# Decoder layer: attention, context adjacency mixing and routed expert feed-forward

A Trainium2 kernel in raw Bass, and a series of changes to it. Each change is traced through the code, then its result is given.

Every engine runs its own instruction stream; the attention and routing part follows one list, `STEPS`, whose stages each engine maps to its own functions. PSUM is divided into the areas `gen`, `proj`, `unit` (two halves used in turn) and `out`; `AREAS` lists the contents of each in order, and `nth` gives a name's index there, from which `filled` takes the count it waits for on `full` and `emptied` the one on `free`. The sync engine loads expert weights into a ring of `RP` slots, the first `RA` of them in `ring` and `ring_dn` and the others in `ring2`, and writes the results out. After `STEPS`, the tensor, scalar and vector engines run the experts in bundles as a staggered pipeline, with rows passing through `slot_dram` and `z_dram`. Semaphores alone order work between engines.

## The inputs

The reference program's inputs, by name, type and shape:

~~~text
x: float32 [4, 256, 256]
ctx_512: float32 [4, 256, 64]
L0_attn_Wqkv: float32 [768, 256]
L0_attn_Wout: float32 [256, 256]
L0_xattn_Wq: float32 [64, 64]
L0_xattn_Wk: float32 [64, 64]
L0_xattn_gamma_raw: float32 []
L0_ffn_gate_w: float32 [256, 64]
L0_ffn_bias: float32 [64]
L0_ffn_w_gate: float32 [64, 256, 96]
L0_ffn_w_up: float32 [64, 256, 96]
L0_ffn_w_down: float32 [64, 96, 256]
L0_ffn_ws_gate: float32 [256, 96]
L0_ffn_ws_up: float32 [256, 96]
L0_ffn_ws_down: float32 [96, 256]
~~~

## The kernel

This version passes the check below. Parts that the changes do not touch are left out, as marked.

~~~python
from contextlib import ExitStack
import numpy as np
import concourse.bass as bass
from concourse import mybir
F32 = mybir.dt.float32
BF16 = mybir.dt.bfloat16
I32 = mybir.dt.int32
ALU = mybir.AluOpType
ACT = mybir.ActivationFunctionType
AX = mybir.AxisListType.X
P = 128
B, S, E = 4, 256, 256
T = B * S
NT = T // P
TPB = S // P
H, D = 16, 16
DC = 64
HC = 4
TOPA = max(1, int(S * 0.3))
NE, KE, FF = 64, 6, 96
NG, KG = 8, 4
CAP = 2 * (2 * 128 * KE // NE)
CP = 64
SCALE = 2.5
NP = NE // 2
EPG = 8
PPG = EPG // 2
NSM = NE // EPG
GROUPS = ((0, 2), (2, 4), (4, 6), (6, 8))
NG2 = len(GROUPS)
RA = 8
RP = 22
ROW = 3 * E // 2
SLOTS = NE * CAP
FAR = 16384
NX = 4
BUNDLES = [(0,), (1,)] + [(p, p + 1) for p in range(2, NP - 2, 2)] + [(NP - 2,), (NP - 1,)]
NB = len(BUNDLES)
HOME = [n for n, pairs in enumerate(BUNDLES) for _ in pairs]
NY = 8
NZ = 8
PIECES = [(t, slice(0, E)) for t in range(NT - 1)] + [(NT - 1, slice(0, E // 2)), (NT - 1, slice(E // 2, E))]
NQ = 4
NS = NP - NQ
WARM_IN, WARM = 10, 30
EPS = 1e-5
NEG = -1e30
TERMS_Q = (0, 0, 0, 1, 1, 2)
TERMS_K = (0, 1, 2, 0, 1, 0)
KT = len(TERMS_Q) * D
HPC = P // D
STEPS = [(step[:-1] if step[0] not in "FGZK" else step[0], int(step[-1] if step[0] not in "FGZK" else step[1:])) for step in """
    X00 A1a0 X10 A1b0 X20 A1a1 MT0 A1c0 F13 A2a0 X21 A1b1 F1 A2b0 X30 F7 A2c0 A1c1 F5 A2d0 A1a2 F1 A1d0 A1b2 A2a1 A2b1
    A1d1 F9 X31 A1a3 F9 U00 F1 U10 F4 A2c1 U20 F1 A2d1 A1c2 A2a2 A1b3 U30 A2b2 U40 U50 MS0 A1d2 F9 ME0 MT1 A2c2 F5 A1c3
    F13 A2d2 D1a0 U01 A2a3 U11 F3 U21 F5 U31 F2 W0 U41 F4 A2b3 U51 F1 ME1 MS1 F5 MT2 D1b0 F4 D1c0 A2c3 F1 A2d3 U02 F1
    A1d3 D1d0 F12 U12 F1 D1e0 U22 D1a1 F1 U32 D20 V0 D1a2 U42 U52 D3a0 ME2 MS2 F3 MT3 F5 D1b1 D1c1 D3b0 F2 U03 G16 D1d1
    U13 D1e1 U23 G6 U33 D21 U43 P0 G1 U53 MS3 G3 Z3 G6 Z3 ME3 MT4 D1b2 D3a1 D1c2 F6 U04 D1d2 U14 Z2 G9 F7 R0 D3b1 R1 G9
    U24 G3 D1e2 U34 Z2 G8 U44 Z1 P1 Z1 D22 F2 U54 G15 ME4 Z2 K15 D3a2 D3b2 Z1 F1 G10 F2 Z1 F1 Z3 K6 MS4 G2 K3 Z5 D1a3 R2
    F3 K2 Z5 G6 D1b3 D1c3 P2 G14 F3 K2 D1d3 F1 G13 F1 D1e3 F1 K7 Z2 D23 K12 Z2 F1 D3a3 F1 D3b3 R3 Z3 K14 G1 F2 G1
""".split()]
S_UNITS = [("S", 0, 0), ("S", 0, 1), ("S", 1, 0), ("S", 1, 1), ("S", 1, 2), ("S", 1, 3)]
T_UNITS = [("T", 1, 0), ("T", 0, 0), ("T", 0, 1), ("T", 1, 1), ("T", 0, 2), ("T", 0, 3)]
AREAS = {"gen": [], "proj": [], "unit": [], "out": []}
USES = {"A1b": ("gen", "xnT"), "A1d": ("gen", "v"), "D1a": ("gen", "aT"), "D1d": ("gen", "onT"), "D1e": ("gen", "att"),
        "D3a": ("gen", "x3T"), "D3b": ("gen", "lg"), "X0": ("proj", "QT"), "X1": ("unit", "KT"), "X2": ("unit", "sim"), "A1c": ("proj", "qk"), "D1b": ("proj", "otok"),
        "P": ("gen", "pos"), "W": ("gen", "gm")}
NORMS = []
for _st, _b in STEPS:
    if (_st, _b) == ("D1e", B - 1):
        AREAS["unit"].append(("att", _b))
    elif _st in USES:
        AREAS[USES[_st][0]].append((USES[_st][1], _b))
    NORMS += {"A1a": [("ln1", _b)], "D1e": [("ln2", _b)], "D2": [("ln3", _b)]}.get(_st, [])
    if _st == "MT" and _b >= 1:
        AREAS["gen"] += [("mT", _b - 1)]
        AREAS["out"] += [(0, _b - 1), (1, _b - 1)]
    if _st[0] == "U":
        _n = int(_st[1])
        AREAS["unit"] += [(T_UNITS[_n], _b - 1)] * (_b >= 1) + [(S_UNITS[_n], _b)] * (_b < B)
AREAS["unit"] += [("sg", 0), ("sg", 1), ("sd", 0)]
AREAS["gen"] += [("pos", NG2 - 1), ("x3S", B - 1)]
AREAS["proj"] += [("sd", 1)]
def nth(area, name):
    return AREAS[area].index(name)
def decoder_kernel(nc, x, cosT, sinT, ctxT, wxT, wqkvT, woT, gamma, gate_w, bias, w_gu, w_dn, ws_gu, ws_dn, out):
    slot_dram = nc.dram_tensor("slot_rows", [SLOTS, ROW], F32, kind="Internal").ap()
    z_dram = nc.dram_tensor("expert_rows", [T * 8, E], F32, kind="Internal").ap()
    with ExitStack() as ctx:
        def sb(name, shape, dt=F32):
            return ctx.enter_context(nc.sbuf_tensor(name, shape, dt))
        def pb(name, shape):
            return ctx.enter_context(nc.psum_tensor(name, shape, F32))
        def sem(name):
            return ctx.enter_context(nc.semaphore(name))
# ... lines 95 to 115 left out
        keep = sb("keep", [P, 4, NE])
        mv = sb("mv", [P, 3, TPB, 2])
        st6 = sb("st6", [P, TPB, 6])
        rstd = sb("rstd", [P, 3, TPB])
        srs = sb("srs", [P, TPB])
        gam = sb("gam", [P, 4])
# ... lines 122 to 127 left out
        ARENA = 31744
# ... lines 129 to 142 left out
        AT = "attention"
# ... lines 144 to 179 left out
        MO = "moe"
# ... lines 181 to 261 left out
        def filled(eng, area, name):
            eng.wait_ge(full[area], nth(area, name) + 1)
        def emptied(eng, area, name):
            n = nth(area, name)
            if area == "unit":
                eng.wait_ge(free["unit"][n % 2], n // 2 + 1)
            else:
                eng.wait_ge(free[area], n + 1)
        def unit_free(name):
            return free["unit"][nth("unit", name) % 2]
        def unit_at(name):
            return unit[:, nth("unit", name) % 2, :]
        def gate_up_weights(p):
            s = p % RP
            if s < RA:
                return ring[:, s].rearrange("p e c g f -> p e c (g f)")
            return ring2[:, s - RA, 0:8 * FF].rearrange("p (e c n) -> p e c n", e=2, c=2)
        def down_weights(p):
            s = p % RP
            return ring_dn[:, s] if s < RA else ring2[:, s - RA, 8 * FF:].rearrange("p (e n) -> p e n", e=2)
        def probs_at(key):
            return prob[:, T_UNITS.index(key), :]
        def slot_half(eng, g, e):
            src = slot_dram[(2 * g + e) * PPG * CAP:(2 * g + e + 1) * PPG * CAP].rearrange("(s q) w -> s (q w)", q=PPG)
            eng.dma_start(xg[CP * e:CP * e + CAP, g % NX].rearrange("p q w -> p (q w)"), src).then_inc(slots_in[g % NX], 16)
        block = ctx.enter_context(nc.Block())
        @block.sync
        def _(sp):
# ... lines 290 to 295 left out
            sp.dma_start(sinb, sinT).then_inc(rope_in, 16)
            sp.dma_start(gam[:, 0:1], gamma.to_broadcast((P, 1))).then_inc(gamma_in, 16)
            for b in range(1, B):
                sp.dma_start(res[:, TPB * b:TPB * b + TPB, :], xv[:, TPB * b:TPB * b + TPB, :]).then_inc(x_in[b], 16)
            sp.dma_start(wo, woT.rearrange("(c p) n -> p c n", p=P)).then_inc(wo_in, 16)
            sp.dma_start(gatew[:, :, :], gate_w.rearrange("(c p) n -> p c n", p=P)).then_inc(moe_in, 16)
            sp.dma_start(wsgu[:, :, :], ws_gu.rearrange("(c p) n -> p c n", p=P)).then_inc(moe_in, 16)
            sp.dma_start(wsdn[:, :], ws_dn).then_inc(moe_in, 16)
            sp.dma_start(biasb[:, :], bias.to_broadcast((P, NE))).then_inc(moe_in, 16)
            def ring_fill(p):
                sp.dma_start(gate_up_weights(p).rearrange("p e c n -> p (e c n)"), w_gu[p]).then_inc(ring_in[p % RP], 16)
                sp.dma_start(down_weights(p)[0:FF].rearrange("p e n -> p (e n)"), w_dn[p]).then_inc(ring_in[p % RP], 16)
            def stack(b, j):
                sp.wait_ge((part0, part1, part2)[j], b + 1)
                for a, dst, terms in ((0, qst, TERMS_Q), (1, kst, TERMS_K)):
                    src = parts[b % 2][:, j, 2 * a:2 * a + 2, :].rearrange("p c s -> p (c s)")
                    for n, term in enumerate(terms):
                        if term == j:
                            to = dst[b % 3][n * D:(n + 1) * D].rearrange("p (g c) s -> p g (c s)", c=2)
                            sp.dma_start(to, src).then_inc(stack_in[b], 16)
            later = {("A2d", 1): range(0, 1), ("A2d", 2): range(1, RA - 6), ("D3a", 1): range(RA - 6, RA + 5), ("D3a", 3): range(RA + 5, RP)}
            for stage, b in STEPS:
                if stage == "A2d":
                    if b >= 3:
                        filled(sp, "unit", (T_UNITS[-1], b - 3))
                    for j in range(3):
                        stack(b, j)
                    if b == B - 1:
                        sp.wait_ge(zero_ready, 1)
                        sp.dma_start(slot_dram.rearrange("(a p) w -> p a w", p=P), blank[:, :].unsqueeze(1).broadcast_to((P, SLOTS // P, ROW))).then_inc(blank_out, 16)
                        zv = z_dram.rearrange("(t p k) n -> t p k n", p=P, k=8)
                        for t in range(NT):
                            sp.dma_start(zv[t, :, 0:KE, :], zero[:, :].unsqueeze(1).broadcast_to((P, KE, E))).then_inc(z_zeroed, 16)
                if (stage, b) == ("D3a", 1):
                    filled(sp, "unit", (T_UNITS[-1], 2))
                    sp.wait_ge(adj_row, B)
                if (stage, b) == ("D3a", B - 1):
                    sp.wait_ge(mixed, TPB)
                for p in later.get((stage, b), ()):
                    ring_fill(p)
            for k in range(KE):
                sp.wait_ge(placed[k], 16 * NT)
            for g in range(NX):
                slot_half(sp, g, 0)
            for p in range(NP - RP):
                sp.wait_ge(y_full, HOME[p] + 1)
                ring_fill(p + RP)
            for s in range(NY):
                sp.wait_ge(scattered[s], 16 * len(range(s, NS, NY)))
            zv = z_dram.rearrange("(t p k) n -> t p k n", p=P, k=8)
            ov = out.rearrange("(t p) e -> t p e", p=P)
            def rows_in(i):
                t, cols = PIECES[i]
                sp.dma_start(zin[:, i % NZ, :, cols], zv[t, :, 0:KE, cols]).then_inc(z_in[i % NZ], 16)
            for i in range(NZ):
                rows_in(i)
            for i, (t, cols) in enumerate(PIECES):
                sp.wait_ge(fin_ready, i + 1)
                sp.dma_start(ov[t, :, cols], fin[:, i % NZ, cols]).then_inc(out_done[i % NZ], 16)
                if i + NZ < len(PIECES):
                    rows_in(i + NZ)
            for s in range(NZ):
                sp.wait_ge(out_done[s], 16 * len(range(s, len(PIECES), NZ)))
        @block.tensor
        def _(pe):
            mm = nc.tensor.matmul
            def claim(area, name):
                n = nth(area, name)
                if area == "unit":
                    if n >= 2:
# ... lines 366 to 368 left out
            def context_projection(m):
                area, name, to = (("proj", ("QT", 0), proj), ("unit", ("KT", 0), unit_at(("KT", 0))))[m]
                claim(area, name)
                if m == 0:
                    pe.wait_ge(pads_ready, 1)
                    pe.wait_ge(ctx_in, 32)
                for n in range(2):
                    last = mm(to[:, n * 512:(n + 1) * 512], wx[:, m, :], ctxs[:, n * 512:(n + 1) * 512], start=True, stop=True)
                last.then_inc(full[area], 1)
# ... lines 378 to 405 left out
            def project_v(b):
                claim("gen", ("v", b))
                for t in range(TPB):
                    for c in range(2):
                        last = mm(gen[:, t * E:(t + 1) * E], xnT[:, b % 2, c, t * P:(t + 1) * P], wqkv[:, c, 2 * E:3 * E], start=(c == 0), stop=(c == 1))
                last.then_inc(full["gen"], 1)
# ... lines 412 to 448 left out
            def shifts_turned(b):
# ... lines 450 to 455 left out
                else:
                    pe.wait_ge(const_ready, 1)
            def units(n):
                def step(b):
                    if n == 0 and b >= 1:
                        emptied(pe, "gen", ("mT", b - 1))
                    if n == 0 and b < B:
                        pe.wait_ge(stack_in[b], 16 * 2 * len(TERMS_Q))
                    if b >= 1:
                        t_unit(b - 1, T_UNITS[n])
                    if b < B:
                        s_unit(b, S_UNITS[n])
                    if b >= 1 and n >= 3:
                        pv(b - 1, n - 3)
                return step
            def last_outputs(b):
                if b >= 1:
                    pv(b - 1, 3)
# ... lines 474 to 494 left out
            def project_last(b):
# ... lines 496 to 500 left out
                for t in range(TPB):
                    for c in range(2):
                        last = mm(to[t], onT[:, c, t * P:(t + 1) * P], wo[:, c, :], start=False, stop=(c == 1))
                    last.then_inc(full["unit"] if t else att_tile, 1)
            def project_out(b):
                if b == B - 1:
# ... lines 507 to 514 left out
                last.then_inc(full["gen"], 1)
            def center_gates(_):
                claim("gen", ("gm", 0))
                pe.wait_ge(average_ready, 1)
# ... lines 519 to 522 left out
            def transpose_rows(b):
                claim("gen", ("x3T", b))
                for t in range(TPB):
                    pe.wait_ge(mixed, t + 1)
                    for c in range(2):
                        last = nc.tensor.transpose(gen[:, (2 * c + t) * P:(2 * c + t + 1) * P], res[:, TPB * b + t, c * P:(c + 1) * P], identf[:, :])
                last.then_inc(full["gen"], 1)
            def transpose_x3(b, name="x3T"):
                claim("gen", (name, b))
                pe.wait_ge(x3_ready, b + 1)
                for c in range(2):
                    for t in range(TPB):
                        last = nc.tensor.transpose(gen[:, (2 * c + t) * P:(2 * c + t + 1) * P], x3[:, TPB * b + t, c * P:(c + 1) * P], identf[:, :])
                last.then_inc(full["gen"], 1)
            def router(b):
                claim("gen", ("lg", b))
                emptied(pe, "gen", ("x3T", b))
# ... lines 540 to 548 left out
            def shared_in(n):
                claim("unit", ("sg", n))
                emptied(pe, "gen", ("x3S" if n else "x3T", 2 * n + 1))
                for g in range(2):
                    for c in range(2):
                        last = mm(unit_at(("sg", n))[0:FF, g * 512:(g + 1) * 512], wsgu[:, c, g * FF:(g + 1) * FF], x3T[:, c, n * 512:(n + 1) * 512], start=(c == 0), stop=(c == 1))
                last.then_inc(full["unit"], 1)
            def shared_out(n):
# ... lines 557 to 562 left out
                last.then_inc(full[area], 1)
            def positions(n):
                claim("gen", ("pos", n))
                pe.wait_ge(sel_ready, n + 1)
                pe.wait_ge(order_ready, 1)
                pe.wait_ge(pick_ready, 1)
                sf = selb.rearrange("p t e -> p (t e)")
                t0, t1 = GROUPS[n]
                for j in range(t1):
                    last = mm(gen[:, t0 * NE:t1 * NE], ones[:, :] if j else tri[:, :], sf[:, (NT - 1 - j + t0) * NE:(NT - 1 - j + t1) * NE], start=(j == 0), stop=(j == t1 - 1))
                last.then_inc(full["gen"], 1)
            def keep_clock(n, area=proj):
                for _ in range(n):
                    mm(area[:, 0:384], ones[:, :], ones[:, :].unsqueeze(1).broadcast_to((P, 3, P)), start=True, stop=True)
# ... lines 577 to 591 left out
                if n >= 2:
                    pe.wait_ge(hid_ready, n - 1)
                for j, p in enumerate(BUNDLES[n]):
                    pe.wait_ge(ring_in[p % RP], 32 * (p // RP + 1))
                    at = (n % 2) * 512 + j * E
                    for c in range(2):
                        for e in range(2):
                            last = mm(unit[CP * e:CP * e + CP, 1, at:at + 2 * FF], xgT[:, n % 2, j, c, CP * e:CP * (e + 1)],
                                      gate_up_weights(p)[:, e, c], start=(c == 0), stop=(c == 1), tile_position=(0, CP * e))
                last.then_inc(gu_full, 1)
            def hidden(n):
                pe.wait_ge(hid_ready, n + 1)
                if n >= 1:
                    pe.wait_ge(ht_free, n)
                for j, _ in enumerate(BUNDLES[n]):
                    last = nc.tensor.transpose(outp[0:FF, j * P:(j + 1) * P], hid[:, n % 2, j, :], identf[:, :])
                last.then_inc(ht_full, 1)
            def down(n):
                pe.wait_ge(ht_free, n + 1)
                if n >= 2:
                    pe.wait_ge(y_free, BUNDLES[n - 2][-1] + 1)
                for j, p in enumerate(BUNDLES[n]):
                    at = (n % 2) * 512 + j * E
                    for e in range(2):
                        last = mm(proj[CP * e:CP * e + CP, at:at + E], hidT[0:FF, n % 2, j, CP * e:CP * (e + 1)],
                                  down_weights(p)[0:FF, e, :], start=True, stop=True, tile_position=(0, CP * e))
                last.then_inc(y_full, 1)
            run = {"X0": lambda b: context_projection(0), "X1": lambda b: context_projection(1), "X2": similarity,
                   "A1b": transpose_norm, "A1c": project_qk, "A1d": project_v, "MT": shifts_turned, "ME": last_outputs,
                   "D1a": adjacency_turned, "D1b": heads_by_token, "D1d": heads_by_dim, "D1e": project_out,
                   "W": center_gates, "K": lambda n: keep_clock(n, unit[:, 1 - nth("unit", ("att", B - 1)) % 2, :]), "D3a": lambda b: transpose_rows(b) if b == B - 1 else transpose_x3(b), "D3b": router, "P": positions, **{f"U{n}": units(n) for n in range(6)}}
            pe.wait_ge(ones_ready, 1)
            keep_clock(WARM_IN)
            for stage, b in STEPS:
                if stage in run:
                    run[stage](b)
            positions(NG2 - 1)
            transpose_x3(B - 1, "x3S")
            shared_in(0)
            shared_in(1)
            shared_out(0)
            shared_out(1)
            emptied(pe, "unit", ("sd", 0))
            emptied(pe, "unit", ("sg", 1))
            pe.wait_ge(placed[KE - 3], 16 * NT)
            keep_clock(WARM, outp)
            emptied(pe, "proj", ("sd", 1))
            for n in range(NB + 3):
                if n < NB:
                    tokens_in(n)
                if 0 <= n - 1 < NB:
                    gate_up(n - 1)
                if 0 <= n - 3 < NB:
                    down(n - 3)
                if 0 <= n - 2 < NB:
                    hidden(n - 2)
            pe.wait_ge(hot_ready, NQ)
            pe.wait_ge(xt_free, NB)
            pe.wait_ge(hid_ready, NB)
            pe.wait_ge(ht_free, NB)
            pe.wait_ge(y_free, NP)
            for t in range(NT):
                to = tail_area[t][:, 0:E]
                mm(to, identf[:, :], res[:, t, :], start=True, stop=False)
                for q in range(NQ):
                    last = mm(to, hot[:, q, t * P:(t + 1) * P], yrow[:, (NS + q) % NY, :], start=False, stop=(q == NQ - 1))
                last.then_inc(last_full, 1)
        @block.scalar
        def _(sc):
            steps = [0]
            act_fn = nc.scalar.activation
            def link(ins):
                steps[0] += 1
                ins.then_inc(act_step, 1)
                sc.wait_ge(act_step, steps[0])
            def copy_queries():
                filled(sc, "proj", ("QT", 0))
                nc.scalar.copy(cq, proj[:, :]).then_inc(free["proj"], 1)
            def similarity(u):
                of = unit_at(("sim", u))
                for h in range(2):
                    if u == 0 and h == 0:
                        sc.wait_ge(sim_first, 1)
                    else:
                        filled(sc, "unit", ("sim", u))
                    t = 4 * u + TPB * h
                    nc.scalar.copy(simS[:, t:t + TPB, :].rearrange("p t s -> p (t s)"), of[:, TPB * S * h:TPB * S * (h + 1)]).then_inc(sim_ready, 1)
            def gates(u):
                if u == 0:
                    sc.wait_ge(gamma_in, 16)
                    act_fn(gam[:, 1:2], gam[:, 0:1], ACT.Sigmoid).then_inc(gamma_sig, 1)
                act_fn(adj[:, 4 * u:4 * u + 4, :].rearrange("p t s -> p (t s)"), unit_at(("sim", u)), ACT.Sigmoid,
                       scale=1.0 / (HC * (DC // HC) ** 0.5)).then_inc(unit_free(("sim", u)), 1)
            def spread(dst, src, kind, b):
                k = int(kind[2]) - 1
                sc.wait_ge(norm_ready, NORMS.index((kind, b)) + 1)
                for t in range(TPB):
                    ins = act_fn(dst[:, t, :], src[:, t, :], ACT.Identity, bias=shift[:, k, t:t + 1], scale=rstd[:, k, t:t + 1])
                return ins
            def rows_of(b):
                return res[:, TPB * b:TPB * b + TPB, :]
            def norm1(b):
                if b >= 2:
                    filled(sc, "gen", ("xnT", b - 2))
                spread(xn[:, b % 2], rows_of(b), "ln1", b).then_inc(xn_ready, 1)
            def weigh_adjacency(b):
                emptied(sc, "gen", ("aT", b))
                for t in range(TPB):
                    ins = act_fn(mix[:, t, :], adj[:, TPB * b + t, :], ACT.Copy, scale=gam[:, 3:4])
                ins.then_inc(spread_ready, 1)
# ... lines 702 to 710 left out
            def moe_input(b):
                spread(x3[:, TPB * b:TPB * b + TPB, :], rows_of(b), "ln3", b).then_inc(x3_ready, 1)
            def norm_dims(b):
                filled(sc, "gen", ("xnT", b))
                nc.scalar.copy(xnT[:, b % 2].rearrange("p c s -> p (c s)"), gen[:, :]).then_inc(free["gen"], 1)
# ... lines 716 to 722 left out
            def first_part(b):
                sc.wait_ge(roped, b + 1)
                if b >= 2:
                    sc.wait_ge(stack_in[b - 2], 16 * 2 * len(TERMS_Q))
                nc.scalar.copy(parts[b % 2][:, 0], qkc).then_inc(part0, 1)
            def second_part(b):
                sc.wait_ge(rest_ready, b + 1)
                nc.scalar.copy(parts[b % 2][:, 1], qkc).then_inc(part1, 1)
            def head_outputs(b, half):
                filled(sc, "out", (half, b))
                if b >= 1:
                    filled(sc, "proj", ("otok", b - 1))
                nc.scalar.copy(oT[:, 2 * half:2 * half + 2, :].rearrange("p g s -> p (g s)"), outp[:, :]).then_inc(free["out"], 1)
            def exponentials(n):
                def step(m):
                    if m == 0:
                        return
# ... lines 740 to 750 left out
            def last_outputs(m):
                if m >= 1:
                    head_outputs(m - 1, 1)
                if m == B:
                    act_fn(gam[:, 0:1], gam[:, 1:2], ACT.Sigmoid)
            def output_dims(b):
                filled(sc, "gen", ("onT", b))
                nc.scalar.copy(onT.rearrange("p c s -> p (c s)"), gen[:, :]).then_inc(free["gen"], 1)
                if b == B - 1:
                    weigh_adjacency(b)
            def x3_dims(b, name="x3T"):
                if b < B - 1:
                    moe_input(b)
                filled(sc, "gen", (name, b))
                nc.scalar.copy(x3T[:, :, b * S:(b + 1) * S], gen[:, :].rearrange("p (c s) -> p c s", c=2)).then_inc(free["gen"], 1)
# ... lines 766 to 776 left out
            def shared_silu(n):
                filled(sc, "unit", ("sg", n))
                act_fn(ssh[0:FF, n * 512:(n + 1) * 512], unit_at(("sg", n))[0:FF, 0:512], ACT.Silu).then_inc(sh_act, 1)
# ... lines 780 to 819 left out
        def _(gp):
            steps = [0]
            def link(ins):
                steps[0] += 1
                ins.then_inc(pool_step, 1)
                gp.wait_ge(pool_step, steps[0])
# ... lines 826 to 831 left out
            def inverse_root(kind, b):
# ... lines 833 to 837 left out
                if b == B - 1 and kind != "ln1":
                    link(pool.tensor_scalar(srs[:, :], mv[:, k, :, 1], EPS, None, ALU.add))
                    pool.tensor_tensor(rstd[:, k, :], srs[:, :], cexp[:, 0:1].broadcast_to((P, TPB)), ALU.pow).then_inc(norm_ready, 1)
                    gp.wait_ge(norm_ready, n + 1)
                    if kind == "ln3":
                        link(pool.tensor_scalar(nmean[:, :], mv[:, k, :, 0], -1.0, None, ALU.mult))
                        pool.tensor_tensor(shift[:, k, :], nmean[:, :], rstd[:, k, :], ALU.mult).then_inc(last_shift, 1)
                    return
                pool.tensor_scalar(nmean[:, :], mv[:, k, :, 0], -1.0, None, ALU.mult)
                link(pool.tensor_scalar(srs[:, :], mv[:, k, :, 1], EPS, None, ALU.add))
                link(pool.tensor_tensor(rstd[:, k, :], srs[:, :], cexp[:, 0:1].broadcast_to((P, TPB)), ALU.pow))
                if kind == "ln2":
                    link(pool.tensor_scalar(rstd[:, k, :], rstd[:, k, :], gam[:, 2:3], None, ALU.mult))
                    link(pool.tensor_scalar(grow[:, :], rstd[:, k, :], 1.0, None, ALU.add))
                pool.tensor_tensor(shift[:, k, :], nmean[:, :], rstd[:, k, :], ALU.mult).then_inc(norm_ready, 1)
                gp.wait_ge(norm_ready, n + 1)
            def constants():
# ... lines 855 to 872 left out
            def gamma_constants():
                gp.wait_ge(gamma_sig, 1)
                link(pool.tensor_scalar(gam[:, 2:3], gam[:, 1:2], -1.0, 1.0, ALU.mult, ALU.add))
                pool.tensor_scalar(gam[:, 3:4], gam[:, 1:2], 0.5, None, ALU.mult).then_inc(gamma_ready, 1)
                gp.wait_ge(gamma_ready, 1)
                link(pool.memset(blank[:, :], 0.0))
# ... lines 879 to 888 left out
            def times_sin(b):
                if b == 0:
                    return
                gp.wait_ge(shuffled, b)
                pool.tensor_tensor(qks, qks, sinb.unsqueeze(1).broadcast_to((P, 4, S)), ALU.mult).then_inc(sin_done, 1)
            def rope_sum(b):
                if b >= 1:
                    gp.wait_ge(sin_done, b + 1)
                    emptied(gp, "proj", ("qk", b))
                    pool.tensor_tensor(qkc, qkc, qks, ALU.add).then_inc(roped, 1)
            def first_rest(b):
                if b >= 1:
                    gp.wait_ge(part0, b + 1)
                    pool.tensor_tensor(qkc, qkc, parts[b % 2][:, 0], ALU.subtract).then_inc(rest_ready, 1)
            def third_part(b):
                if b >= 1:
                    gp.wait_ge(part1, b + 1)
                    pool.tensor_tensor(parts[b % 2][:, 2], qkc, parts[b % 2][:, 1], ALU.subtract).then_inc(part2, 1)
                if b == 1:
                    gamma_constants()
                if b == 2:
                    moe_constants()
            def shift_parts(b):
# ... lines 912 to 919 left out
                link(pool.tensor_copy(nmp[:, :, H:2 * H], nmr))
                pool.tensor_tensor(nmp[:, :, 2 * H:3 * H], nmr, nmp[:, :, H:2 * H], ALU.subtract).then_inc(shift_ready, 1)
            def routing_constants(_):
                filled(gp, "gen", ("v", B - 1))
# ... lines 924 to 961 left out
            def scatter(p):
                gp.wait_ge(y_free, p + 1)
                pool.indirect_dma_start(out=z_dram, out_offset=bass.IndirectOffsetOnAxis(ap=rowi[:, p:p + 1], axis=0),
                                        in_=yrow[:, p % NY, :], in_offset=None, bounds_check=last_row,
                                        oob_is_err=False).then_inc(scattered[p % NY], 16)
# ... lines 967 to 972 left out
        def _(ve):
            steps = [0]
            v = nc.vector
            def mark(ins):
                steps[0] += 1
                ins.then_inc(dve_step, 1)
                return steps[0]
            def need(n):
                ve.wait_ge(dve_step, n)
            def link(ins):
                need(mark(ins))
# ... lines 984 to 1014 left out
            def fill(n):
                for _ in range(n):
                    at_tile[0] = max(at_tile[0], next(filler))
            def stats(kind, b, src):
                k = int(kind[2]) - 1
                if NORMS.index((kind, b)):
                    ve.wait_ge(var_ready, NORMS.index((kind, b)))
                ends = [mark(v.bn_stats(st6[:, t, :], src[:, t, :])) for t in range(TPB)]
                if kind == "ln1" and b:
                    ve.wait_ge(xn_ready, b)
                if kind == "ln3" and b:
                    ve.wait_ge(x3_ready, b)
                for t in range(TPB):
                    need(ends[t])
                    ins = v.bn_aggr(mv[:, k, t, :], st6[:, t, :])
                ins.then_inc(var_ready, 1)
            def pads():
                v.memset(ones[:, :], 1.0).then_inc(ones_ready, 1)
                v.memset(ctxs[DC:P, :], 0.0)
                v.memset(wx[DC:P, :, :], 0.0)
                v.memset(wx[0:DC, :, DC:P], 0.0).then_inc(pads_ready, 1)
            def copy_keys():
                filled(ve, "unit", ("KT", 0))
                v.tensor_copy(ck, unit_at(("KT", 0))).then_inc(unit_free(("KT", 0)), 1)
            def rows_of(b):
                return res[:, TPB * b:TPB * b + TPB, :]
            def adj_of(b):
                return adj[:, TPB * b:TPB * b + TPB, :]
            def norm1_stats(b):
                ve.wait_ge(x_in[b], 16)
                stats("ln1", b, rows_of(b))
            def rope_products(b):
# ... lines 1047 to 1054 left out
                else:
                    ins.then_inc(shuffled, 1)
                v.tensor_tensor(qkc, pv, cosb.unsqueeze(1).broadcast_to((P, 4, S)), ALU.mult).then_inc(free["proj"], 1)
                if b == 0:
                    need(done)
                    v.tensor_tensor(qks, qks, sinb.unsqueeze(1).broadcast_to((P, 4, S)), ALU.mult).then_inc(sin_done, 1)
            def rope_sum(b):
                if b >= 1:
                    return
                ve.wait_ge(sin_done, b + 1)
                emptied(ve, "proj", ("qk", b))
                v.tensor_tensor(qkc, qkc, qks, ALU.add).then_inc(roped, 1)
            def first_rest(b):
                if b == 0:
                    ve.wait_ge(part0, 1)
                    v.tensor_tensor(qkc, qkc, parts[0][:, 0], ALU.subtract).then_inc(rest_ready, 1)
            def third_part(b):
                if b == 0:
                    ve.wait_ge(part1, 1)
                    v.tensor_tensor(parts[0][:, 2], qkc, parts[0][:, 1], ALU.subtract).then_inc(part2, 1)
            def shifts_turned(b):
                if b >= 1:
                    filled(ve, "gen", ("mT", b - 1))
                    if b >= 2:
                        filled(ve, "unit", (T_UNITS[-1], b - 2))
                    v.tensor_copy(nmT, genb[:, 0:S]).then_inc(free["gen"], 1)
            def maxima(i):
                def step(b):
                    if b == B:
                        return
# ... lines 1085 to 1089 left out
                    v.tensor_reduce(nmax[:, t, c * u:c * u + c], unit_at((key, b)).rearrange("p (h k) -> p h k", k=n), axis=AX,
                                    op=ALU.max, negate=True).then_inc(unit_free((key, b)), 1)
                return step
            def add_transposed(b):
                filled(ve, "gen", ("aT", b))
                v.tensor_tensor(adj_of(b), adj_of(b), gen[:, :].rearrange("p (t e) -> p t e", t=TPB), ALU.add).then_inc(free["gen"], 1)
            def head_average(b):
                filled(ve, "proj", ("otok", b))
                ov = proj[:, :].rearrange("p (t h d) -> p t h d", t=TPB, d=32)
                link(v.reciprocal(rec, ov[:, :, :, D]))
                if b >= 1:
                    filled(ve, "gen", ("onT", b - 1))
                v.tensor_tensor(otok.rearrange("p t (h d) -> p t h d", d=D), ov[:, :, :, 0:D],
                                rec.unsqueeze(3).broadcast_to((P, TPB, H, D)), ALU.mult).then_inc(free["proj"], 1)
            def center_gates():
                filled(ve, "gen", ("gm", 0))
                ve.wait_ge(moe_in, 64)
                v.tensor_tensor(gatec[:, :, :], gatew[:, :, :], gen[:, 0:NE].unsqueeze(1).broadcast_to((P, 2, NE)), ALU.subtract).then_inc(free["gen"], 1)
            def last_residual(b):
                of = [unit_at(("att", b))[:, t * 512:t * 512 + E] for t in range(TPB)]
                ve.wait_ge(var_ready, NORMS.index(("ln2", b)))
                for t in range(TPB):
                    if t == 0:
                        ve.wait_ge(att_tile, 1)
                    else:
                        filled(ve, "unit", ("att", b))
                    need(mark(v.bn_stats(st6[:, t, :], of[t])))
                    ins = v.bn_aggr(mv[:, 1, t, :], st6[:, t, :])
                    if t == 0:
                        ve.wait_ge(spread_ready, b + 1)
                        v.tensor_tensor(res[:, TPB * b, :], of[0], mix[:, 0, :], ALU.add)
                ins.then_inc(var_ready, 1)
                ve.wait_ge(var_ready, NORMS.index(("ln2", b)) + 1)
                for t in range(TPB):
                    v.tensor_scalar(wo[:, t, :], of[t], mv[:, 1, t, 0:1], gam[:, 2:3], ALU.subtract, ALU.mult)
                v.tensor_tensor(res[:, TPB * b + 1, :], of[1], mix[:, 1, :], ALU.add).then_inc(unit_free(("att", b)), 1)
            def last_mixing(b):
                emptied(ve, "unit", ("att", b))
                ve.wait_ge(norm_ready, NORMS.index(("ln2", b)) + 1)
                for t in range(TPB):
                    r = res[:, TPB * b + t, :]
                    v.scalar_tensor_tensor(r, wo[:, t, :], rstd[:, 1, t:t + 1], r, ALU.mult, ALU.add).then_inc(mixed, 1)
                ve.wait_ge(mixed, TPB)
                stats("ln3", b, rows_of(b))
            def attention_residual(b):
                if b == B - 1:
                    last_residual(b)
                    return
                filled(ve, "gen", ("att", b))
                v.tensor_tensor(rows_of(b), rows_of(b), gen[:, :].rearrange("p (t e) -> p t e", t=TPB), ALU.add).then_inc(free["gen"], 1)
                emptied(ve, "gen", ("att", b))
                stats("ln2", b, rows_of(b))
            def mixing(b):
                if b == B - 1:
                    last_mixing(b)
                    return
                ve.wait_ge(norm_ready, NORMS.index(("ln2", b)) + 1)
                ve.wait_ge(spread_ready, b + 1)
                for t in range(TPB):
                    r = res[:, TPB * b + t, :]
                    end = mark(v.scalar_tensor_tensor(r, r, grow[:, t:t + 1], mix[:, t, :], ALU.mult, ALU.add))
                need(end)
                stats("ln3", b, rows_of(b))
            def routing(n):
                t0, t1 = GROUPS[n]
                nt = t1 - t0
                ts = slice(t0, t1)
                gs = slice(t0 * NG, t1 * NG)
                if n == 0:
                    ve.wait_ge(stack_in[B - 1], 16 * 2 * len(TERMS_Q))
                    filled(ve, "gen", ("v", B - 1))
                    ve.wait_ge(pick_ready, 1)
                emptied(ve, "gen", ("lg", (t1 - 1) // TPB))
                done = mark(v.tensor_tensor(sbias[:, ts], score[:, ts], biasb[:, :].unsqueeze(1).broadcast_to((P, nt, NE)), ALU.add))
                yield
                g8 = sbias[:, ts].rearrange("p t (g j) -> p (t g) j", j=NE // NG)
# ... lines 1166 to 1173 left out
                v.tensor_tensor(cross, high[:, :, 0:2].unsqueeze(3).broadcast_to((P, nt * NG, 2, 2)),
                                high[:, :, 2:4].unsqueeze(2).broadcast_to((P, nt * NG, 2, 2)), ALU.add)
                yield
                near = high.rearrange("p g (i j) -> p g i j", j=2)
                v.tensor_tensor(sums[:, :, 8:10], near[:, :, :, 0], near[:, :, :, 1], ALU.add)
                yield
                need(low_done)
                done = mark(v.tensor_tensor(sums[:, :, 0:4], high, low, ALU.add))
                yield
                need(done)
# ... lines 1184 to 1240 left out
                yield
                v.tensor_tensor_scan(fl(rank[:, ts]), fl(keep[:, 0:nt, :]), fl(kept[:, ts]), 0.0, ALU.mult, ALU.add).then_inc(free["gen"], 1)
                yield
                need(done)
# ... lines 1245 to 1250 left out
                need(done)
                v.tensor_scalar(place[:, ts], top8[:, ts], -1.0, float(FAR), ALU.mult, ALU.add).then_inc(place_ready, 1)
                yield
            routers = [routing(n) for n in range(NG2)]
            router_at = [0]
            def route_next(n):
                router_at[0] = n
            def route_some(n):
                for _ in range(n):
                    next(routers[router_at[0]], None)
            def shared_hidden(n):
                ve.wait_ge(sh_act, n + 1)
                cols = slice(n * 512, (n + 1) * 512)
                v.tensor_tensor(hsh[0:FF, cols], ssh[0:FF, cols], unit_at(("sg", n))[0:FF, 512:1024], ALU.mult).then_inc(unit_free(("sg", n)), 1)
            def shared_add(n):
                area, of = (("unit", unit_at(("sd", 0))), ("proj", proj[:, :]))[n]
                filled(ve, area, ("sd", n))
                r = res[:, 4 * n:4 * n + 4, :].rearrange("p t e -> p (t e)")
                v.tensor_tensor(r, r, of, ALU.add).then_inc(free["proj"] if n else unit_free(("sd", 0)), 1)
            def slot_meta(g):
                ve.wait_ge(slots_in[g % NX], 32 * (g // NX + 1))
# ... lines 1272 to 1292 left out
            def one_hot(q):
                v.tensor_scalar(hot[:, q, :], count, slot_token[:, q:q + 1], None, ALU.is_equal).then_inc(hot_ready, 1)
# ... lines 1295 to 1314 left out
            for m in range(NB + 3):
# ... lines 1316 to 1324 left out
                if 0 <= m - 1 < NB:
# ... lines 1326 to 1330 left out
                    gates = unit[:, 1, (n % 2) * 512:(n % 2) * 512 + k * E].rearrange("p (j w) -> p j w", j=k)
                    v.tensor_tensor(hid[:, n % 2, 0:k, :], act[:, n % 2, 0:k, :], gates[:, :, FF:2 * FF], ALU.mult).then_inc(hid_ready, 1)
                if 0 <= m - 2 < NB:
                    n = m - 2
# ... lines 1335 to 1347 left out
            for i, (t, cols) in enumerate(PIECES):
# ... lines 1349 to 1357 left out
                need(rest)
                v.tensor_tensor(fin[:, i % NZ, cols], z[:, 0, cols], z[:, 2, cols], ALU.add).then_inc(fin_ready, 1)
def rope_tables():
    inv = 1.0 / np.float32(10000.0) ** (np.arange(0, D, 2, dtype=np.float32) / np.float32(D))
# ... lines 1362 to 1366 left out
def kernel(x, ctx_512, L0_attn_Wqkv, L0_attn_Wout, L0_xattn_Wq, L0_xattn_Wk, L0_xattn_gamma_raw, L0_ffn_gate_w, L0_ffn_bias,
# ... lines 1368 to 1393 left out
    for name, arr in ins.items():
        arr = _np.ascontiguousarray(arr)
        arrays[f"in_{name}"] = arr
        args.append(nc.dram_tensor(f"in_{name}", arr.shape, _mybir.dt.from_np(arr.dtype), kind="ExternalInput").ap())
    args.append(nc.dram_tensor("out_0", (T, E), _mybir.dt.float32, kind="ExternalOutput").ap())
# ... lines 1399 to 1402 left out
~~~

## The check

Each version is built for the chip and then run in the instruction-level simulator with its race detector on. The run must end, and the outputs must be finite and agree with the reference within bounds. A version can fail by a data race (a PSUM bank conflict among them), a semaphore race, a deadlock, NaN or inf, wrong values, a read of memory that it has not written, or a refusal by the build. The simulator fills memory that was never written with NaN and refuses most reads of bytes that still belong to an earlier tile.

## Change 1, to the kernel above

~~~diff
--- before.py
+++ after.py
@@ -49,14 +49,14 @@
 TERMS_K = (0, 1, 2, 0, 1, 0)
 KT = len(TERMS_Q) * D
 HPC = P // D
-STEPS = [(step[:-1] if step[0] not in "FGZK" else step[0], int(step[-1] if step[0] not in "FGZK" else step[1:])) for step in """
+STEPS = [(step[:-1] if step[0] not in "FGZ" else step[0], int(step[-1] if step[0] not in "FGZ" else step[1:])) for step in """
     X00 A1a0 X10 A1b0 X20 A1a1 MT0 A1c0 F13 A2a0 X21 A1b1 F1 A2b0 X30 F7 A2c0 A1c1 F5 A2d0 A1a2 F1 A1d0 A1b2 A2a1 A2b1
     A1d1 F9 X31 A1a3 F9 U00 F1 U10 F4 A2c1 U20 F1 A2d1 A1c2 A2a2 A1b3 U30 A2b2 U40 U50 MS0 A1d2 F9 ME0 MT1 A2c2 F5 A1c3
     F13 A2d2 D1a0 U01 A2a3 U11 F3 U21 F5 U31 F2 W0 U41 F4 A2b3 U51 F1 ME1 MS1 F5 MT2 D1b0 F4 D1c0 A2c3 F1 A2d3 U02 F1
     A1d3 D1d0 F12 U12 F1 D1e0 U22 D1a1 F1 U32 D20 V0 D1a2 U42 U52 D3a0 ME2 MS2 F3 MT3 F5 D1b1 D1c1 D3b0 F2 U03 G16 D1d1
     U13 D1e1 U23 G6 U33 D21 U43 P0 G1 U53 MS3 G3 Z3 G6 Z3 ME3 MT4 D1b2 D3a1 D1c2 F6 U04 D1d2 U14 Z2 G9 F7 R0 D3b1 R1 G9
-    U24 G3 D1e2 U34 Z2 G8 U44 Z1 P1 Z1 D22 F2 U54 G15 ME4 Z2 K15 D3a2 D3b2 Z1 F1 G10 F2 Z1 F1 Z3 K6 MS4 G2 K3 Z5 D1a3 R2
-    F3 K2 Z5 G6 D1b3 D1c3 P2 G14 F3 K2 D1d3 F1 G13 F1 D1e3 F1 K7 Z2 D23 K12 Z2 F1 D3a3 F1 D3b3 R3 Z3 K14 G1 F2 G1
+    U24 G3 D1e2 U34 Z2 G8 U44 Z1 P1 Z1 D22 F2 U54 G15 ME4 Z2 D3a2 D3b2 Z1 F1 G10 F2 Z1 F1 Z3 MS4 G2 Z5 D1a3 R2 F3 Z5 G6
+    D1b3 D1c3 P2 G14 F3 D1d3 F1 G13 F1 D1e3 F1 Z2 D23 Z2 F1 D3a3 F1 D3b3 R3 Z3 G1 F2 G1
 """.split()]
 S_UNITS = [("S", 0, 0), ("S", 0, 1), ("S", 1, 0), ("S", 1, 1), ("S", 1, 2), ("S", 1, 3)]
 T_UNITS = [("T", 1, 0), ("T", 0, 0), ("T", 0, 1), ("T", 1, 1), ("T", 0, 2), ("T", 0, 3)]
~~~

The change deletes every `K` step from `STEPS` and takes `K` out of the letters the parser treats specially, leaving the `"K"` entry of `run` in place. Two things are to be checked: whether every remaining step parses to the same stage and number in the same order, and whether no later reader of `unit` relies on the `keep_clock` writes to its idle half.

Eight tokens go: `K15`, `K6`, `K3`, `K2` twice, `K7`, `K12` and `K14`. The others keep their sequence. Of these only `F` and `G` tokens carry longer numbers, such as `G16`, and those letters stay in the special list with `Z`; the rest still split into `step[:-1]` and a last digit. `USES`, `NORMS` and the `MT` and `U` branches have no `K` key, so `AREAS` and every `nth` are unchanged.

By those indices `("att", B - 1)` is entry 51 of `unit`: 3 entries from `X1` and `X2`, then 48 from `U`. `keep_clock` therefore wrote half 0, with no wait and no `then_inc`. The next entry in half 0 is `("sg", 0)`, number 52. `shared_in` opens both its 512-column parts with `start=(c == 0)`, and `shared_silu` and `shared_hidden` read only the `0:FF` partitions it wrote. `shared_add` reads the half after `shared_out`; a leftover 128, ones against ones, would already spoil `res` in the passing kernel. Nothing there is unwritten either, since `context_projection(1)` covers all 1024 columns at `X10`.

Verdict: it passes the check.

Result: the version passed the check.

## Change 2, to the kernel above

~~~diff
--- before.py
+++ after.py
@@ -619,7 +619,7 @@
             run = {"X0": lambda b: context_projection(0), "X1": lambda b: context_projection(1), "X2": similarity,
                    "A1b": transpose_norm, "A1c": project_qk, "A1d": project_v, "MT": shifts_turned, "ME": last_outputs,
                    "D1a": adjacency_turned, "D1b": heads_by_token, "D1d": heads_by_dim, "D1e": project_out,
-                   "W": center_gates, "K": lambda n: keep_clock(n, unit[:, 1 - nth("unit", ("att", B - 1)) % 2, :]), "D3a": lambda b: transpose_rows(b) if b == B - 1 else transpose_x3(b), "D3b": router, "P": positions, **{f"U{n}": units(n) for n in range(6)}}
+                   "W": center_gates, "D3a": lambda b: transpose_rows(b) if b == B - 1 else transpose_x3(b), "D3b": router, "P": positions, **{f"U{n}": units(n) for n in range(6)}}
             pe.wait_ge(ones_ready, 1)
             keep_clock(WARM_IN)
             for stage, b in STEPS:
~~~

The change removes the `"K"` entry from `run`, so the tensor engine skips the `K` steps that remain in `STEPS`. Two things are to be checked: whether every later read of `unit` takes only bytes that matmuls other than `keep_clock` wrote, and whether no wait, `claim` or `full` count on any engine depends on the skipped steps.

A `K` step called `keep_clock` on `unit[:, 1 - nth("unit", ("att", B - 1)) % 2, :]`. Ahead of that name `AREAS["unit"]` holds one `KT`, two `sim` and 6 + 3 × 12 + 6 `U` entries, so it is entry 51 and the matmuls landed in columns 0 to 383 of half 0. `K15`, the earliest, follows `U54`, which fills entry 50; the next entry in half 0 is `("sg", 0)`, number 52. `shared_in` starts that one afresh with `start=(c == 0)`, and its readers take `[0:FF, 0:512]` and `[0:FF, 512:1024]`, the bytes it wrote. `shared_add` reads the half after `shared_out`, and a 128 surviving there would already be added to `res` in the passing kernel. `X10` wrote the whole half long before, so no byte is unwritten.

The `mm(area[:, 0:384], ...)` in `keep_clock` has no `then_inc`, and no wait or `claim` precedes it there. `USES`, `NORMS` and the `U` and `MT` branches know no `K`, so every `nth` stands. `if stage in run` passes over the tuples, and all counts remain equal.

Verdict: it passes the check.

Result: the version passed the check.

## Change 3, on top of change 2

~~~diff
--- before.py
+++ after.py
@@ -625,6 +625,7 @@
             for stage, b in STEPS:
                 if stage in run:
                     run[stage](b)
+            positions(NG2 - 2)
             positions(NG2 - 1)
             transpose_x3(B - 1, "x3S")
             shared_in(0)
~~~

The change makes the tensor engine call `positions(NG2 - 2)` once more after the `STEPS` loop, just before `positions(NG2 - 1)`. Two things are to be checked: whether each `filled` wait on `full["gen"]` still matches the `AREAS["gen"]` entry it names, and whether `claim` for the repeated `("pos", NG2 - 2)` holds its writes to `gen` until the preceding contents have been read.

A `filled` wait on `gen` is for `nth(area, name) + 1`. The `STEPS` loop gives 35 entries of `AREAS["gen"]`, ending with `("lg", 3)` at index 34; `("pos", 3)` is 35 and `("x3S", 3)` is 36. `router(3)` brings `full["gen"]` to 35. The repeat's own `last.then_inc(full["gen"], 1)` makes it 36, the count for `("pos", 3)`, before `positions(3)` has run, so later waits pass one fill early.

`claim` computes `n = nth(area, name)`, which for `("pos", 2)` is 31 both times. Whatever it waits for by that index was met at `P2`, as were `sel_ready` 3, `order_ready` and `pick_ready`. No stage in `run` follows `D3b3`, so straight after `router(3)` the tensor engine writes `gen[:, 256:384]` while the logits of `("lg", 3)` are still to be read; `routing` awaits exactly that entry with `emptied`. `gen` is 512 fp32 columns, one 2 KiB bank. The Trainium skill's PSUM page makes a tensor-engine write beside another engine's read in one bank and quadrant a collision, whatever the columns. The waits for `("pos", 3)` and `("x3S", 3)` come only after those logits are read, so the collision is met before the shifted counts.

Verdict: it fails with a data race.

Result: the version failed with a data race.

~~~text
PsumBankConflict: PSUM bank conflict (core 0): Activation READ(gen) and the earlier PE WRITE(gen) both use PSUM bank 6, partitions 0-31, and nothing orders them: the earlier instruction is PE instruction #996 and engine Activation is only synchronized with PE instructions through #990. Two engines may not access one 2048-byte PSUM bank within the same 32-partition quadrant at the same time, reads included and whether or not their bytes overlap (here partitions 0-127 on PE and 0-127 on Activation): the bank is one single-ported RAM per partition and the hardware does not arbitrate. On trn2 the NEFF runs to completion and NRT reports TRAINIUM_NC_ERROR_TYPE_PSUM_COLLISION (NRT_EXEC_COMPLETED_WITH_ERR, code 1004), a colliding read can return corrupted data and a colliding Activation or DVE write is mostly dropped; measured for every pairing of a PE write, an Activation read or write and a DVE read or write in one block, clean across quadrants and across banks. Order the two with a semaphore wait, or put them on different banks. (neuron-cc's scheduler fences such pairs, in a pass concourse does not run; Tile serializes the accesses to each PSUM bank.)
[cut]
~~~
